# A change to a kernel

A Trainium2 kernel in Tile for eight cores. Each change is traced through the code before it is run; then its result is given, and at the end why.

## The inputs

From the reference program:

~~~python
kernel_name = 'mk_xattn_ffn_d1_seqx_r8_9eff33'
~~~

The reference program's inputs, by name, type and shape, before any split over the cores:

~~~text
x: bfloat16 [4, 256, 256]
ctx_512: bfloat16 [4, 256, 64]
L0_xattn_W0: bfloat16 [8, 64, 32]
L0_xattn_a_self0: bfloat16 [8, 32]
L0_xattn_a_neigh0: bfloat16 [8, 32]
L0_xattn_b0: bfloat16 [8, 32]
L0_xattn_W1: bfloat16 [8, 256, 32]
L0_xattn_a_self1: bfloat16 [8, 32]
L0_xattn_a_neigh1: bfloat16 [8, 32]
L0_xattn_b1: bfloat16 [8, 32]
L0_ffn_attn_norm_w: bfloat16 [256]
L0_ffn_q_w: bfloat16 [2048, 256]
L0_ffn_k_w: bfloat16 [512, 256]
L0_ffn_v_w: bfloat16 [512, 256]
L0_ffn_o_w: bfloat16 [256, 2048]
L0_ffn_q_norm_w: bfloat16 [128]
L0_ffn_k_norm_w: bfloat16 [128]
L0_ffn_ffn_norm_w: bfloat16 [256]
L0_ffn_gate_w: bfloat16 [8, 256]
L0_ffn_wg: bfloat16 [8, 176, 256]
L0_ffn_wu: bfloat16 [8, 176, 256]
L0_ffn_wd: bfloat16 [8, 256, 176]
~~~

## The kernel

This version passes the check below. Parts that the changes do not touch are left out, as marked.

~~~python
import numpy as np
import ml_dtypes
import concourse.bass as bass
from concourse import mybir, dve_ops
from concourse.replica_groups import get_dma_mask_from_physical, logical_to_physical_core_id
from concourse.libnrt import PhysicalAddress
F = mybir.dt.float32
BF = mybir.dt.bfloat16
H16 = mybir.dt.float16
AF = mybir.ActivationFunctionType
ALU = mybir.AluOpType
AX = mybir.AxisListType
def input_shard_spec():
    b = ("core_a", "core_b")
    return {
        "x": (b, "hbm", None),
        "ctx_512": (b, None, None),
        "L0_ffn_q_w": ("hbm", None),
        "L0_ffn_k_w": ("hbm", None),
        "L0_ffn_v_w": ("hbm", None),
        "L0_ffn_o_w": (None, "hbm"),
    }
def _tables():
    freqs = 1.0 / 1000000.0 ** (np.arange(0, 128, 2, dtype=np.float32) / 128)
    ang = np.outer(np.arange(256, dtype=np.float32), freqs).astype(np.float32)
    cos, sin = np.cos(ang), np.sin(ang)
    cT = np.concatenate([cos.T, cos.T], 0)
    sT = np.concatenate([sin.T, sin.T], 0)
    cr = np.concatenate([cos, cos], 1).reshape(2, 128, 128).transpose(1, 0, 2).reshape(128, 256)
    sr = np.concatenate([-sin, sin], 1).reshape(2, 128, 128).transpose(1, 0, 2).reshape(128, 256)
    ident = np.eye(128, dtype=np.float32)
    t = np.arange(128)
    mask = np.where(t[None, :] <= t[:, None], 0.0, -1e30).astype(np.float32)
    iota = np.tile(np.arange(8, dtype=np.float32), (128, 1))
    first = np.concatenate([ident, mask], 1).astype(ml_dtypes.bfloat16)
    return first, np.concatenate([cT, sT, cr, sr, iota], 1).astype(ml_dtypes.bfloat16)
PLAN = [
    ("K0", 0, 0), ("hv", 2, -1), ("K1", 0, 0), ("eps", 2, -1), ("rv", 3, -1), ("ksq0", 1, -1), ("Q0", 0, 2),
    ("kn1", 2, -1), ("Q1", 0, 2), ("kln", 1, -1), ("kn0", 2, -1), ("krope1", 3, -1), ("V", 0, 0), ("kra0", 2, -1),
    ("qcp0", 1, -1), ("ksq1", 1, -1), ("krb0", 2, -1), ("Q2", 0, 2), ("qma0", 2, -1), ("qcp1", 1, -1), ("kd0", 2, -1),
    ("qmb0", 2, -1), ("qcp2", 1, -1), ("krope0", 2, -1), ("qs0", 2, -1), ("ktr0", 0, 0), ("rk1", 3, -1),
    ("qma1", 2, -1), ("Q3", 0, 2), ("kev0", 1, -1), ("qmb1", 2, -1), ("qss0", 0, 2), ("qs1", 2, -1), ("qcp3", 1, -1),
    ("sc0", 0, 0), ("qma2", 2, -1), ("vx", 1, -1), ("kd1", 2, -1), ("sc1", 0, 0), ("qs3", 3, -1), ("mx0", 2, -1),
    ("qss1", 0, 1), ("qn0", 1, -1), ("sc2", 0, 0), ("mx1", 2, -1), ("qn1", 1, -1), ("sc3", 0, 0), ("nm0", 2, -1),
    ("qmb2", 2, -1), ("ex0", 1, -1), ("ktr1", 0, 1), ("mx2", 2, -1), ("nm1", 2, -1), ("mx3", 2, -1), ("kev1", 1, -1),
    ("tr0", 0, 2), ("ex1", 1, -1), ("nm3", 2, -1), ("qs2", 2, -1), ("sc4", 0, 0), ("nm2", 2, -1), ("qma3", 2, -1),
    ("qss2", 0, 1), ("qmb3", 2, -1), ("sc5", 0, 0), ("qn2", 1, -1), ("ae0", 2, -1), ("tr1", 0, 1), ("ex2", 1, -1),
    ("mx5", 2, -1), ("pv0", 0, 2), ("mx4", 2, -1), ("ex3", 1, -1), ("sc6", 0, 0), ("nm5", 2, -1), ("nm4", 2, -1),
    ("ae1", 2, -1), ("tr2", 0, 1), ("ex4", 1, -1), ("rc0", 2, -1), ("mx6", 2, -1), ("sc7", 0, 0), ("ae2", 2, -1),
    ("pv1", 0, 2), ("ex5", 1, -1), ("tr3", 0, 1), ("mx7", 2, -1), ("tr4", 0, 1), ("an0", 2, -1), ("nm7", 2, -1),
    ("ae3", 2, -1), ("pv2", 0, 2), ("nm6", 2, -1), ("ae4", 2, -1), ("tt0", 0, 1), ("ex6", 1, -1), ("rc2", 2, -1),
    ("rc1", 2, -1), ("tr5", 0, 1), ("an1", 2, -1), ("an2", 2, -1), ("ao0", 1, -1), ("pv3", 0, 2), ("ae5", 2, -1),
    ("ex7", 1, -1), ("pv4", 0, 0), ("tt1", 0, 1), ("rc3", 2, -1), ("po0", 0, 0), ("tr6", 0, 1), ("an3", 2, -1),
    ("po1", 0, 0), ("y", 3, -1), ("op0", 0, -1), ("ao1", 2, -1), ("pv5", 0, 2), ("rc4", 2, -1), ("ae6", 2, -1),
    ("tt2", 0, 0), ("tr7", 0, 1), ("op1", 0, -1), ("ao2", 2, -1), ("ae7", 1, -1), ("an4", 2, -1), ("pv6", 0, 2),
    ("tt3", 0, 1), ("rc5", 2, -1), ("op2", 0, -1), ("rc6", 2, -1), ("ao3", 1, -1), ("tt4", 0, 0), ("an6", 2, -1),
    ("ao4", 1, -1), ("an5", 2, -1), ("pde2", 0, 0), ("op3", 0, -1), ("pv7", 0, 2), ("tt5", 0, 1), ("op4", 0, -1),
    ("rc7", 2, -1), ("ao5", 1, -1), ("tt6", 0, 2), ("an7", 2, -1), ("ao6", 1, -1), ("pde1", 0, 0), ("vde1", 2, -1),
    ("vde2", 2, -1), ("tt7", 0, 1), ("op5", 0, -1), ("ao7", 1, -1), ("op6", 0, -1), ("op7", 0, -1),
]
PLAN_E3 = [("pde3", 0, 0), ("vde3", 2, -1)]
PLAN2 = [
    ("hid", 2, -1), ("ha0", 2, -1), ("ha1", 1, -1), ("sq", 2, -1), ("lm", 0, 1), ("pu0", 0, 0), ("mx", 2, -1),
    ("r3", 3, -1), ("pg0", 0, 0), ("ix", 2, -1), ("d2", 2, -1), ("uc0", 1, -1), ("if", 2, -1), ("pu1", 0, 0),
    ("ma", 2, -1), ("xh", 3, -1), ("t1", 1, -1), ("mb", 2, -1), ("pg1", 0, 0), ("th0", 1, -1), ("ms", 2, -1),
    ("md", 2, -1), ("pu2", 0, 0), ("cu", 2, -1), ("uc1", 1, -1), ("us0", 2, -1), ("pg2", 0, 0), ("th1", 1, -1),
    ("pr0", 2, -1), ("pu3", 0, 0), ("us1", 2, -1), ("uc2", 1, -1), ("dl", 2, -1), ("mt0", 0, 2), ("pr1", 2, -1),
    ("th2", 1, -1), ("pg3", 0, 0), ("us2", 2, -1), ("mt1", 0, 2), ("me0", 2, -1), ("t8", 1, -1),
    ("uc3", 1, -1), ("pr2", 2, -1), ("th3", 1, -1), ("ea", 2, -1), ("me1", 2, -1), ("dw0", 0, 1), ("us3", 2, -1),
    ("mt2", 0, 2), ("eb", 2, -1), ("pr3", 2, -1), ("dw1", 0, -1), ("ec", 2, -1), ("me2", 2, -1),
    ("mt3", 0, 2), ("dn", 2, -1), ("dw2", 0, -1), ("dn2", 2, -1), ("me3", 2, -1), ("rd", 2, -1), ("cb", 2, -1),
    ("dw3", 0, -1), ("fo", 2, -1),
]
def kernel(tc, ins, outs):
    nc = tc.nc
    ins = {k: v[tuple(slice(None) for _ in v.shape)] for k, v in ins.items()}
    out = outs[0][:, :, :]
    V, S, G, PE, SP = nc.vector, nc.scalar, nc.gpsimd, nc.tensor, nc.sync
    RG = [list(range(8))]
    t_first, t_rest = _tables()
    const_a = nc.inline_tensor(t_first, name="const_a")
    const_b = nc.inline_tensor(t_rest, name="const_b")
    X = {k.replace("L0_xattn_", "").replace("L0_ffn_", ""): v for k, v in ins.items()}
    with (
        tc.sbuf_pool(name="w", bufs=1) as wp,
        tc.sbuf_pool(name="t", bufs=2) as tp,
        tc.psum_pool(name="ps", bufs=1) as pp,
    ):
        cnt = [0]
        def W(shape, dt=BF, name=None):
            cnt[0] += 1
            return wp.tile(shape, dt, name=name or f"w{cnt[0]}", tag=f"w{cnt[0]}")
        def T(shape, dt, tag, bufs=2):
            return tp.tile(shape, dt, name=tag, tag=tag, bufs=bufs)
        def PZ(shape, dt=F):
            return pp.tile(shape, dt, name="z", tag="z", bufs=4)
        def PB(shape, dt=F):
            return pp.tile(shape, dt, name="b", tag="b", bufs=2)
        def PW(shape, dt=BF):
            return pp.tile(shape, dt, name="wt", tag="wt", bufs=2)
        def PBB(shape):
            return PB(shape, BF)
        def PZ_bf(shape):
            return PZ(shape, BF)
        def ecopy(E, o, i):
            (E.copy if E is S else E.tensor_copy)(o, i)
        S.preload_act_table_set("natural_log_exp_and_others")
        junk = W([128, 256])
        V.memset(junk[:], 0.0)
        ctx = W([128, 2, 128])
        V.memset(ctx[:, :, 64:128], 0.0)
        V.memset(ctx[:, :, 64:65], 1.0)
        W0 = W([128, 8, 32])
        V.memset(W0[64:128], 0.0)
        hsel = W([128, 2], F)
        for arm in tc.SwitchCoreId([mybir.EngineType.DVE]):
            V.memset(hsel[:, 0:1], 1.0 - arm.logical % 2)
            V.memset(hsel[:, 1:2], float(arm.logical % 2))
        SP.dma_start(out=ctx[:, :, 0:64], in_=ins["ctx_512"][0].rearrange("(c p) f -> p c f", p=128))
        ca = W([128, 256])
        S.dma_start(out=ca[:], in_=const_a[:, :])
        ident = ca[:, 0:128]
        maskd = ca[:, 128:256]
        SP.dma_start(out=W0[0:64], in_=X["W0"].rearrange("h f o -> f h o"))
        aas = W([128, 4, 256])
        def aload(eng, i, n, k):
            eng.dma_start(out=aas[0:k, i, :], in_=X[n].flatten().partition_broadcast(k))
        aload(S, 0, "a_self0", 64)
        aload(G, 1, "a_neigh0", 64)
        x_bf = W([128, 256])
        SP.dma_start(out=x_bf[:], in_=ins["x"][0])
        S.dma_start(out=W0[64:65].rearrange("p h o -> p (h o)"), in_=X["b0"].flatten().unsqueeze(0))
        W1 = W([128, 2, 8, 32])
        for c in range(2):
            (S, SP)[c].dma_start(
                out=W1[:, c], in_=X["W1"][:, c * 128 : (c + 1) * 128, :].rearrange("h f o -> f h o")
            )
        aload(G, 2, "a_self1", 128)
        aload(G, 3, "a_neigh1", 128)
        b1 = W([128, 256])
        nws = W([128, 5])
        wkb = W([128, 128])
        cb = W([128, 1032])
        SP.dma_start(out=cb[:], in_=const_b[:, :])
        cT = cb[:, 0:256]
        sT = cb[:, 256:512]
        cr = cb[:, 512:768].rearrange("p (r d) -> p r d", r=2)
        sr = cb[:, 768:1024].rearrange("p (r d) -> p r d", r=2)
        iota8 = cb[:, 1024:1032]
        kw = W([128, 4, 256])
        SP.dma_start(out=kw[:, 0:2], in_=X["k_w"].rearrange("(j p) d -> p j d", p=128))
        SP.dma_start(out=kw[:, 2:4], in_=X["v_w"].rearrange("(j p) d -> p j d", p=128))
        qw = W([128, 8, 256])
        SP.dma_start(out=qw[:], in_=X["q_w"].rearrange("(j p) d -> p j d", p=128))
        ow = W([128, 2, 1024])
        SP.dma_start(out=ow[:], in_=X["o_w"].rearrange("(c p) o -> p c o", p=128))
        SP.dma_start(out=b1[:], in_=X["b1"].flatten().partition_broadcast(128))
        with nc.allow_non_contiguous_dma(reason="small norm weight columns"):
            SP.dma_start(out=nws[:, 0:2], in_=X["attn_norm_w"].rearrange("(c p) -> p c", p=128))
            SP.dma_start(out=nws[:, 4:5], in_=X["q_norm_w"].rearrange("(c p) -> p c", p=128))
            SP.dma_start(out=nws[:, 2:4], in_=X["ffn_norm_w"].rearrange("(c p) -> p c", p=128))
        SP.dma_start(out=wkb[:], in_=X["k_norm_w"].partition_broadcast(128))
        gw = W([8, 256])
        SP.dma_start(out=gw[:], in_=X["gate_w"][:, :])
        wg = W([128, 11, 256])
        SP.dma_start(out=wg[:], in_=X["wg"].flatten_outer_dims().rearrange("(k p) d -> p k d", p=128))
        wu = W([128, 11, 256])
        SP.dma_start(out=wu[:], in_=X["wu"].flatten_outer_dims().rearrange("(k p) d -> p k d", p=128))
        wd = W([128, 2, 8, 176])
        mhalf = W([128, 4], F)
        V.memset(mhalf[:], -0.5)
        eps5 = W([128, 1], F)
        V.memset(eps5[:], 1e-5)
        onec = W([128, 1])
        V.memset(onec[:], 1.0)
        U0 = W([128, 2, 8])
        V.memset(U0[:], 0.0)
        fx = W([128, 2, 8, 33], H16)
        G.memset(fx[:, :, :, 32:33], 1.0)
        fx1 = W([128, 2, 8, 33], H16)
        G.memset(fx1[:, :, :, 32:33], 1.0)
        ev = W([128, 3, 256])
        ev2 = W([128, 4, 256])
        vx = W([128, 2, 2, 129])
        G.memset(vx[:, :, :, 128:129], 1.0)
        avg = W([128, 128])
        G.memset(avg[:], 1.0 / 128)
        U1 = W([128, 2, 2, 8])
        up = W([128, 2, 2, 8, 32], F)
        for i in range(2):
            G.tensor_tensor(
                up[:, i].rearrange("p c h o -> p c (h o)"), W1[:].rearrange("p c h o -> p c (h o)"),
                aas[:, 2 + i, :].unsqueeze(1).to_broadcast([128, 2, 256]), ALU.mult,
            )
        upv = up[:].rearrange("p i c h o -> p (i c h) o")
        for w_ in (16, 8, 4, 2):
            G.tensor_tensor(upv[:, :, 0:w_], upv[:, :, 0:w_], upv[:, :, w_ : 2 * w_], ALU.add)
        u1_done = G.tensor_tensor(
            U1[:].rearrange("p i c h -> p (i c h)"), upv[:, :, 0], upv[:, :, 1], ALU.add
        )
        with tc.issue_after(u1_done.ins):
            G.memset(ev[:], 0.0)
            G.memset(ev2[:], 0.0)
            xm1 = W([128, 256], F)
            G.tensor_scalar(xm1[:], x_bf[:], -1.0, None, ALU.add)
        def rsqrt_act(o, i, bias):
            ln = W([128, o.shape[1]], F)
            S.activation(ln[:], i, AF.Ln, bias=bias)
            S.activation(o, ln[:], AF.Exp, scale=-0.5)
        wkvT = W([128, 2, 512])
        wqT = W([128, 2, 1024])
        owT = W([128, 8, 256])
        wgT = W([128, 2, 1408])
        wuT = W([128, 2, 1408])
        wdT = W([128, 12, 256])
        gT = W([128, 2, 8])
        def tr_kv(c):
            pt = PW([128, 4, 128])
            for j in range(4):
                PE.transpose(pt[:, j, :], kw[:, j, c * 128 : (c + 1) * 128], ident)
            return lambda E: ecopy(E, wkvT[:, c, :], pt[:].rearrange("p j o -> p (j o)"))
        def tr_q(c):
            pt = PW([128, 8, 128])
            for j in range(8):
                PE.transpose(pt[:, j, :], qw[:, j, c * 128 : (c + 1) * 128], ident)
            return lambda E: ecopy(E, wqT[:, c, :], pt[:].rearrange("p j o -> p (j o)"))
        def tr_o(c):
            pt = PW([128, 8, 128])
            for j in range(8):
                PE.transpose(pt[:, j, :], ow[:, c, j * 128 : (j + 1) * 128], ident)
            return lambda E: ecopy(E, owT[:, :, c * 128 : (c + 1) * 128], pt[:])
        def tr_gu(n, PW=PW):
            src, dst = ((wg, wgT), (wu, wuT))[n // 4]
            c = n % 4 // 2
            lo, hi = ((0, 6), (6, 11))[n % 2]
            pt = PW([128, 8, 128])
            for k in range(lo, hi):
                PE.transpose(pt[:, k - lo, :], src[:, k, c * 128 : (c + 1) * 128], ident)
            return lambda E: ecopy(
                E, dst[:, c, lo * 128 : hi * 128], pt[:, 0 : hi - lo, :].rearrange("p k o -> p (k o)")
            )
        wdf = [wd[:, c].rearrange("p e i -> p (e i)") for c in range(2)]
        blocks = [(352 * i + o, w) for i in range(4) for o, w in ((0, 128), (128, 128), (256, 96))]
        def tr_d(i, PW=PW):
            pt = PW([128, 3, 2, 128])
            for k in range(3):
                lo, w = blocks[3 * i + k]
                for c in range(2):
                    PE.transpose(pt[0:w, k, c, :], wdf[c][:, lo : lo + w], ident)
            def ev(E):
                ecopy(E, wdT[:, 3 * i : 3 * i + 2, :], pt[:, 0:2].rearrange("p k c o -> p k (c o)"))
                ecopy(E, wdT[0:96, 3 * i + 2, :], pt[0:96, 2].rearrange("p c o -> p (c o)"))
            return ev
        def tr_g(PW=PW):
            pt = PW([128, 2, 8])
            for c in range(2):
                PE.transpose(pt[:, c, :], gw[:, c * 128 : (c + 1) * 128], ident[0:8, 0:8])
            return lambda E: ecopy(E, gT[:], pt[:])
        def peer(arm, rank):
            ph = logical_to_physical_core_id(arm.logical - arm.logical % 8 + rank, arm.node_id_4)
            pa = PhysicalAddress.from_phys(ph, node_id=arm.node_id_4)
            return pa, get_dma_mask_from_physical(arm.pa.phys, ph)
        def peer_mask(arm, src, dst):
            base_ = arm.logical - arm.logical % 8
            ph = [logical_to_physical_core_id(base_ + r, arm.node_id_4) for r in (src, dst)]
            return get_dma_mask_from_physical(*ph)
        def exchange(full, own):
            with tc.collective(replica_groups=RG, shared_outs=[full[:]], sems=1, alternate_barrier_sems=True) as cc:
                (recv,) = cc.sems
                for arm in tc.SwitchCoreId([mybir.EngineType.Pool]):
                    rank = arm.logical % 8
                    me, m0 = peer(arm, rank)
                    pa, m1 = peer(arm, rank ^ 1)
                    cc.remote_dma_fused(
                        [
                            bass.RemoteDMATransfer(
                                dma_engine_mask=m0 & m1,
                                srcs=[own],
                                dsts=[
                                    bass.Dst(full[:, rank % 2], rid=q.rid, pnc=q.pnc, write_sem=recv.sem)
                                    for q in (pa, me)
                                ],
                            )
                        ]
                    )
                cc.wait_inc(recv, 32, acquire=[full[:]])
        ENG = {mybir.EngineType.PE, mybir.EngineType.Activation, mybir.EngineType.DVE}
        with tc.manual_schedule(engines=ENG):
            def warm(n, k=256):
                if n:
                    ps = PW([128, 256], F)
                    for i in range(n):
                        PE.matmul(ps[:, 0:k], junk[:, 0:128], junk[:, 0:k], start=True, stop=True)
            warm(8)
            ident16 = W([128, 128], H16)
            S.copy(ident16[:], ident)
            cxT = W([128, 2, 128], H16)
            cxo = W([128, 128], H16)
            pt = PB([128, 2, 128], BF)
            for c in range(2):
                PE.transpose(pt[:, c, :], ctx[:, c, :], ident)
            V.tensor_copy(cxT[:], pt[:])
            V.tensor_scalar(cxo[:], cxT[:, 0, :], hsel[:, 0:1], None, ALU.mult)
            V.scalar_tensor_tensor(cxo[:], cxT[:, 1, :], hsel[:, 1:2], cxo[:], ALU.mult, ALU.add)
            warm(10)
            pr = W([128, 2, 256])
            with nc.allow_low_precision("bf16 projection vector"):
                for i in (1, 0):
                    V.tensor_tensor(pr[0:64, i], W0[0:64].rearrange("p h o -> p (h o)"), aas[0:64, i], ALU.mult)
                V.tensor_reduce(
                    U0[0:64].rearrange("p i h -> p (i h)"), pr[0:64].rearrange("p i (h o) -> p (i h) o", h=8), AX.X, ALU.add
                )
            st = W([128, 6], F)
            mv = W([128, 2], F)
            V.bn_stats(st[:], x_bf[:])
            V.bn_aggr(mv[:], st[:])
            rstd = W([128, 1], F)
            Bm = W([128, 256], F)
            class Gat:
                def __init__(g_, U, n, own, every, f, fin):
                    g_.U, g_.n, g_.own, g_.every, g_.f, g_.fin = U, n, own, every, f, fin
                    g_.z, g_.L, g_.nm, g_.p, g_.pt, g_.pT, g_.pv, g_.r, g_.e = ({} for _ in range(9))
                    g_.zs = {}
                def s(g_, g, cs):
                    if g not in g_.z:
                        g_.z[g] = PZ([128, 2, 256])
                    for c in cs:
                        PE.matmul(
                            g_.z[g][:], g_.own[c],
                            g_.U(0, c)[:, 2 * g : 2 * g + 2].unsqueeze(2).to_broadcast([128, 2, 256]),
                            start=(c == 0), stop=False, skip_group_check=True,
                        )
                def w(g_, g):
                    for k in range(2):
                        h = 2 * g + k
                        for c in range(g_.n):
                            PE.matmul(
                                g_.z[g][:, k, :], g_.U(1, c)[:, h : h + 1].to_broadcast([128, 128]), g_.every[c],
                                start=False, stop=False, skip_group_check=True,
                            )
                def relu(g_, g):
                    g_.L[g] = T([128, 2, 256], BF, "gL", 4)
                    S.activation(g_.L[g][:], g_.z[g][:], AF.Relu, scale=4.0)
                def acc(g_, g):
                    PE.matmul(g_.z[g][:], ident, g_.L[g][:], start=False, stop=True, skip_group_check=True)
                def mask(g_, g):
                    z = g_.z[g]
                    g_.zs[g] = [T([128, 256], F, f"gz{k}", 4) for k in range(2)]
                    g_.nm[g] = [T([128, 1], F, f"gnm{k}", 4) for k in range(2)]
                    for k in range(2):
                        V.custom_op(
                            dve_ops.TENSOR_TENSOR_REDUCE_ADD_MIN,
                            out=g_.zs[g][k][:], in0=z[:, k], in1=Bm[:], s0=3.0e38, s1=-0.2, accum_out=g_.nm[g][k][:],
                        )
                def exp(g_, g):
                    g_.p[g] = T([128, 2, 256], H16, "gp", 4)
                    for k in range(2):
                        S.activation(g_.p[g][:, k], g_.zs[g][k][:], AF.Exp, bias=g_.nm[g][k][:], scale=-1.0)
                def tr(g_, g):
                    g_.pt[g] = PB([128, 4, 128], H16)
                    for k in range(2):
                        for c in range(2):
                            PE.transpose(
                                g_.pt[g][:, 2 * k + c, :], g_.p[g][:, k, c * 128 : (c + 1) * 128], ident16[:]
                            )
                def ev(g_, g, E=V):
                    g_.pT[g] = T([128, 4, 128], H16, "gpT", 4)
                    ecopy(E, g_.pT[g][:], g_.pt[g][:])
                def pvm(g_, q):
                    g_.pv[q] = PZ([128, 4, 33])
                    for k in range(4):
                        for c in range(2):
                            PE.matmul(
                                g_.pv[q][:, k, :], g_.pT[2 * q + k // 2][:, 2 * (k % 2) + c, :],
                                g_.f[:, c, 4 * q + k, :], start=(c == 0), stop=(c == 1),
                            )
                def norm(g_, q):
                    pv = g_.pv[q]
                    g_.r[q] = T([128, 128], F, "gr")
                    ri = T([128, 4], F, "gri")
                    V.reciprocal(ri[:], pv[:, :, 32])
                    V.tensor_tensor(
                        g_.r[q][:].rearrange("p (h o) -> p h o", h=4), pv[:, :, 0:32],
                        ri[:].unsqueeze(2).to_broadcast([128, 4, 32]), ALU.mult,
                    )
                def fexp(g_, q):
                    g_.e[q] = T([128, 128], F, "ge")
                    S.activation(g_.e[q][:], g_.r[q][:], AF.Exp)
            hTo = W([128, 2, 128], H16)
            hT2 = W([128, 2, 256], H16)
            hT = hT2[:].rearrange("p r (c n) -> p r c n", c=2)
            rm0, h0t = {}, {}
            a = Gat(
                lambda i, c: U0[:, i, :], 1, [cxo[:]], [cxT[:].rearrange("p c n -> p (c n)")], fx, None
            )
            b_ = Gat(
                lambda i, c: U1[:, i, c, :], 2, [hTo[:, c, :] for c in range(2)],
                [hT[:, :, c, :] for c in range(2)], fx1, None,
            )
            def elu0(q):
                rm0[q] = T([128, 128], F, "grm")
                V.tensor_scalar(rm0[q][:], a.r[q][:], 0.0, -1.0, ALU.max, ALU.add)
            def h0(q):
                h0t[q] = T([128, 128], H16, "h0")
                V.scalar_tensor_tensor(h0t[q][:], a.e[q][:], 1.0, rm0[q][:], ALU.min, ALU.add)
            def h0T(q, E):
                pt = PB([128, 128], H16)
                PE.transpose(pt[:], h0t[q][:], ident16[:])
                ecopy(E, hTo[:, q, :], pt[:])
            pf = PB([128, 2, 256])
            for r in range(2):
                PE.matmul(
                    pf[:, r, :], cxT[:, r, :], W0[:].rearrange("p h o -> p (h o)"), start=True, stop=True,
                    skip_group_check=True,
                )
            S.copy(fx[:, :, :, 0:32], pf[:].rearrange("p r (h o) -> p r h o", h=8))
            rsqrt_act(rstd[:], mv[:, 1:2], eps5[:])
            a.s(0, [0]), a.w(0), a.relu(0), a.s(1, [0]), a.w(1), a.relu(1)
            a.s(2, [0]), a.w(2), a.relu(2), a.acc(0), a.s(3, [0]), a.w(3), a.relu(3), a.acc(1)
            V.tensor_scalar(Bm[:], x_bf[:], mv[:, 0:1], rstd[:], ALU.subtract, ALU.mult)
            V.tensor_scalar(Bm[:], Bm[:], 5e10, -5e10, ALU.mult, ALU.add)
            a.mask(0), a.acc(2), a.acc(3), a.mask(1), a.exp(0), warm(3)
            a.tr(0), a.mask(2), a.exp(1), a.ev(0), warm(2), a.tr(1), a.mask(3)
            a.exp(2), a.ev(1)
            kv0 = tr_kv(0)
            a.tr(2), a.exp(3), a.ev(2), a.pvm(0), a.norm(0), kv0(S)
            kv1 = tr_kv(1)
            a.tr(3), a.fexp(0), a.ev(3), elu0(0), a.pvm(1)
            kv1(S)
            q0 = tr_q(0)
            gu1 = tr_gu(1, PZ_bf)
            a.norm(1), h0(0), a.fexp(1), gu1(S), elu0(1), h0(1), h0T(0, V)
            q1 = tr_q(1)
            h0T(1, V)
            V.memset(wd[:, 0, 0, 0:1], 0.0)
            for c in range(2):
                SP.dma_start(out=wd[:, c], in_=X["wd"][:, c * 128 : (c + 1) * 128, :].rearrange("e p i -> p e i"))
            for g in range(4):
                b_.s(g, [0])
            for g in range(4):
                b_.s(g, [1])
            gu0 = tr_gu(0)
            exchange(hT2, hTo[:].rearrange("p c n -> p (c n)"))
        with tc.manual_schedule(engines=ENG | {mybir.EngineType.Pool}):
            q0(S), q1(V)
            nwsf = W([128, 5], F)
            V.tensor_copy(nwsf[:], nws[:])
            CA = W([128, 2, 128])
            SB = W([128, 2, 128])
            for r_ in range(2):
                V.tensor_tensor(CA[:, r_, :], cr[:, r_, :], wkb[:], ALU.mult)
                V.tensor_tensor(SB[:, r_, 0:64], sr[:, r_, 0:64], wkb[:, 64:128], ALU.mult)
                V.tensor_tensor(SB[:, r_, 64:128], sr[:, r_, 64:128], wkb[:, 0:64], ALU.mult)
            TC = W([128, 256])
            TS = W([128, 256])
            V.tensor_scalar(TC[:], cT, nwsf[:, 4:5], None, ALU.mult)
            V.tensor_scalar(TS[:], sT, nwsf[:, 4:5], None, ALU.mult)
            gu0(V)
            dgh = W([128, 2, 128], H16)
            for r_ in range(2):
                V.tensor_scalar(dgh[:, r_], ident16[:], hsel[:, r_ : r_ + 1], None, ALU.mult)
            x1 = W([128, 256], F)
            st2 = W([128, 2, 6], F)
            def elu1(q):
                rm0[q] = T([128, 128], F, "grm")
                V.scalar_tensor_tensor(
                    rm0[q][:], b_.r[q][:], 0.0, xm1[:, 128 * q : 128 * q + 128], ALU.max, ALU.add
                )
            def h1(q):
                sl = slice(128 * q, 128 * q + 128)
                V.scalar_tensor_tensor(x1[:, sl], b_.e[q][:], 1.0, rm0[q][:], ALU.min, ALU.add)
            b_.w(0), b_.relu(0), b_.w(1), b_.relu(1)
            b_.w(2), b_.acc(0), b_.relu(2)
            b_.w(3), b_.acc(1), b_.relu(3), b_.mask(0), b_.mask(1), b_.acc(2)
            pf = PW([128, 2, 256], F)
            for r in range(2):
                for c in range(2):
                    PE.matmul(
                        pf[:, r, :], hT[:, r, c, :], W1[:, c].rearrange("p h o -> p (h o)"), start=(c == 0), stop=False,
                        skip_group_check=True,
                    )
                PE.matmul(pf[:, r, :], avg[:], b1[:], start=False, stop=True, skip_group_check=True)
            b_.acc(3), b_.exp(0), b_.mask(2), b_.mask(3)
            b_.tr(0), b_.exp(1), b_.ev(0)
            V.tensor_copy(fx1[:, :, :, 0:32], pf[:].rearrange("p r (h o) -> p r h o", h=8))
            o0 = tr_o(0)
            b_.tr(1), b_.exp(2), b_.ev(1)
            gu5 = tr_gu(5, PZ_bf)
            b_.tr(2), b_.exp(3), b_.ev(2), b_.pvm(0), o0(S), b_.norm(0)
            gu2 = tr_gu(2)
            b_.tr(3), b_.fexp(0), b_.ev(3), elu1(0)
            b_.pvm(1), gu2(S), h1(0)
            o1 = tr_o(1)
            ri = T([128, 4], F, "gri")
            V.reciprocal(ri[:], b_.pv[1][:, :, 32])
            V.bn_stats(st2[:, 0], x1[:, 0:128])
            b_.r[1] = T([128, 128], F, "gr")
            V.tensor_tensor(
                b_.r[1][:].rearrange("p (h o) -> p h o", h=4), b_.pv[1][:, :, 0:32],
                ri[:].unsqueeze(2).to_broadcast([128, 4, 32]), ALU.mult,
            )
            b_.fexp(1), gu5(S), elu1(1)
            h1(1)
            o1(S)
            gu3 = tr_gu(3, PZ_bf)
            wb = PB([128, 256])
            for i in range(4):
                PE.matmul(wb[:], junk[:, 0:128], junk[:], start=True, stop=True)
            V.bn_stats(st2[:, 1], x1[:, 128:256])
            mv2 = W([128, 2], F)
            V.bn_aggr(mv2[:], st2[:])
            hc = W([128, 256])
            for c in range(2):
                V.tensor_scalar(
                    hc[:, c * 128 : c * 128 + 128], x1[:, c * 128 : c * 128 + 128], mv2[:, 0:1], None, ALU.subtract
                )
            msg = W([128, 258])
            v2 = W([128, 1], F)
            V.tensor_scalar(v2[:], mv2[:, 1:2], 1.0 + 1e-6, 1e-11, ALU.mult, ALU.add)
            pt = [PB([128, 128], BF) for c in range(2)]
            for c in range(2):
                PE.transpose(pt[c][:], hc[:, c * 128 : (c + 1) * 128], ident)
            V.tensor_copy(msg[:, 256:257], v2[:])
            V.tensor_scalar(msg[:, 0:128], pt[0][:], nwsf[:, 0:1], None, ALU.mult)
            V.tensor_tensor(msg[:, 257:258], v2[:], msg[:, 256:257], ALU.subtract)
            S.activation(msg[:, 128:256], pt[1][:], AF.Copy, scale=nwsf[:, 1:2])
            ry = W([128, 1], F)
            gu3(S)
            rsqrt_act(ry[:], mv2[:, 1:2], eps5[:])
            hm = W([128, 2, 258])
            exchange(hm, msg[:])
            hnT = hm[:, :, 0:256].rearrange("p r (c n) -> p r c n", c=2)
            gu4 = tr_gu(4)
            gu4(V)
            gu6 = tr_gu(6)
            gu7 = tr_gu(7, PZ_bf)
            gu6(V), gu7(V)
            tg = tr_g(PBB)
            de0 = tr_d(0, PZ_bf)
            tg(V), de0(S)
            ksq = W([128, 2, 2], F)
            kln = W([128, 2], F)
            rk = [W([128, 2], F) for g in range(2)]
            ke = W([128, 2], F)
            kn = [W([128, 2, 128]) for g in range(2)]
            kro = W([128, 2, 2, 2, 128])
            km = W([128, 2, 2, 128])
            kT = W([128, 2, 2, 256])
            dg = W([128, 2, 2, 128])
            hv = W([128, 2], F)
            rv = W([128, 2], F)
            epk = W([128, 2], F)
            epq = W([128, 2], F)
            qb = W([128, 8, 256])
            m1 = W([128, 8, 256])
            m2 = W([128, 8, 256])
            qsq = W([128, 8, 256])
            qln = W([128, 2, 8], F)
            rq = W([128, 2, 8], F)
            AT = W([128, 8, 256])
            y = W([128, 256], H16)
            ps = {}
            def engine(e):
                return {0: PE, 1: S, 2: V, 3: G}[e]
            def alloc(t, shape, dt=F):
                return (PZ, PB, PW)[t](shape, dt)
            def op_hv(n, E, t):
                V.tensor_tensor(hv[:], hm[:, :, 256], hm[:, :, 257], ALU.add)
            def op_eps(n, E, t):
                V.tensor_scalar(epk[:], hv[:], 1e-6, None, ALU.mult)
                V.tensor_scalar(epq[:], hv[:], 128e-6, None, ALU.mult)
            def op_rv(n, E, t):
                G.tensor_tensor(rv[:], hv[:], mhalf[:, 0:2], ALU.pow)
            def op_K(g, E, t):
                ps["K", g] = alloc(t, [128, 2, 128])
                for r_ in range(2):
                    for c in range(2):
                        PE.matmul(
                            ps["K", g][:, r_], hnT[:, r_, c, :], wkvT[:, c, 128 * g : 128 * g + 128], start=(c == 0),
                            stop=(c == 1), skip_group_check=True,
                        )
            def op_V(n, E, t):
                ps["V"] = alloc(t, [128, 2, 256])
                for r_ in range(2):
                    for c in range(2):
                        PE.matmul(
                            ps["V"][:, r_], hnT[:, r_, c, :], wkvT[:, c, 256:512], start=(c == 0), stop=(c == 1),
                            skip_group_check=True,
                        )
            def op_vx(n, E, t):
                for r_ in range(2):
                    S.activation(
                        vx[:, r_, :, 0:128], ps["V"][:, r_].rearrange("p (g d) -> p g d", g=2), AF.Copy,
                        scale=rv[:, r_ : r_ + 1],
                    )
            def op_ksq(g, E, t):
                for r_ in range(2):
                    sq = T([128, 128], BF, "ksq")
                    S.activation(sq[:], ps["K", g][:, r_], AF.Square, accum_out=ksq[:, g, r_ : r_ + 1])
            def op_kln(n, E, t):
                for r_ in range(2):
                    S.activation(
                        kln[:, r_ : r_ + 1], ksq[:, 0, r_ : r_ + 1], AF.Ln, bias=epk[:, r_ : r_ + 1], scale=1.0 / 128
                    )
                S.activation(rk[0][:], kln[:], AF.Exp, scale=-0.5)
            def op_rk(n, E, t):
                G.tensor_scalar(ke[:], ksq[:, 1], 1.0 / 128, None, ALU.mult)
                G.tensor_tensor(ke[:], ke[:], epk[:], ALU.add)
                G.tensor_tensor(rk[1][:], ke[:], mhalf[:, 0:2], ALU.pow)
            def ksrc(g):
                return kn[g][:]
            def op_kra(g, E, t):
                E.tensor_tensor(kro[:, 0, :, g], ksrc(g), CA[:], ALU.mult)
                E.tensor_tensor(km[:, :, g, 0:64], ksrc(g)[:, :, 64:128], SB[:, :, 0:64], ALU.mult)
                E.tensor_tensor(km[:, :, g, 64:128], ksrc(g)[:, :, 0:64], SB[:, :, 64:128], ALU.mult)
            def op_krb(g, E, t):
                E.tensor_tensor(kro[:, 0, :, g], kro[:, 0, :, g], km[:, :, g], ALU.add)
            def op_krope(g, E, t):
                if g:
                    op_kra(g, E, t), op_krb(g, E, t)
                E.tensor_copy(kro[:, 1, :, g, 0:64], kro[:, 0, :, g, 64:128])
                E.tensor_scalar(kro[:, 1, :, g, 64:128], kro[:, 0, :, g, 0:64], -1.0, None, ALU.mult)
            def op_kd(g, E, t):
                for r_ in range(2):
                    E.tensor_scalar(dg[:, g, r_], ident, rk[g][:, r_ : r_ + 1], None, ALU.mult)
            def op_kn(g, E, t):
                ecopy(E, kn[g][:], ps["K", g][:])
            def op_ktr(g, E, t):
                pt = ps["ktr", g] = alloc(t, [128, 2, 256])
                for v_ in range(2):
                    for r_ in range(2):
                        PE.matmul(
                            pt[:, v_, r_ * 128 : r_ * 128 + 128], kro[:, v_, r_, g, :], dg[:, g, r_], start=True, stop=True,
                            skip_group_check=True,
                        )
            def op_kev(g, E, t):
                ecopy(E, kT[:, :, g, :], ps["ktr", g][:])
            def op_Q(j2, E, t):
                pq = ps["Q", j2] = alloc(t, [128, 2, 256])
                for jj in range(2):
                    j = 2 * j2 + jj
                    for c in range(2):
                        PE.matmul(
                            pq[:, jj, :], wqT[:, c, j * 128 : (j + 1) * 128], hnT[:, :, c, :],
                            start=(c == 0), stop=(c == 1),
                        )
            def op_qcp(j2, E, t):
                S.copy(qb[:, 2 * j2 : 2 * j2 + 2], ps["Q", j2][:])
            def op_qma(j2, E, t, m=m1, tab=TC):
                js = slice(2 * j2, 2 * j2 + 2)
                E.tensor_tensor(m[:, js], qb[:, js], tab[:].unsqueeze(1).to_broadcast([128, 2, 256]), ALU.mult)
            def op_qmb(j2, E, t):
                op_qma(j2, E, t, m2, TS)
            def op_qs(j2, E, t):
                js = slice(2 * j2, 2 * j2 + 2)
                if E is S:
                    S.activation(qsq[:, js], qb[:, js], AF.Square)
                else:
                    E.tensor_tensor(qsq[:, js], qb[:, js], qb[:, js], ALU.mult)
            def heads(n):
                return range(2 * n, 2 * n + 2) if n < 2 else range(4, 8)
            def op_qss(n, E, t):
                pt = ps["qss", n] = alloc(t, [128, 2, len(heads(n))])
                for i, j in enumerate(heads(n)):
                    for r_ in range(2):
                        PE.matmul(
                            pt[:, r_, i : i + 1], qsq[:, j, r_ * 128 : (r_ + 1) * 128], onec[:], start=True, stop=True,
                            skip_group_check=True,
                        )
            def op_qn(n, E, t):
                js = slice(heads(n)[0], heads(n)[-1] + 1)
                for r_ in range(2):
                    S.activation(qln[:, r_, js], ps["qss", n][:, r_], AF.Ln, bias=epq[:, r_ : r_ + 1])
                S.activation(rq[:, :, js], qln[:, :, js], AF.Exp, scale=-0.5)
            def op_sc(j, E, t):
                g = j // 4
                sc = ps["sc", j] = alloc(t, [128, 384])
                for v_, m in enumerate((m1, m2)):
                    PE.matmul(sc[:, 0:128], m[:, j, 0:128], kT[:, v_, g, 0:128], start=(v_ == 0), stop=False)
                PE.matmul(sc[:, 0:128], ident, maskd, start=False, stop=True)
                for v_, m in enumerate((m1, m2)):
                    PE.matmul(
                        sc[:, 128:384], m[:, j, 128:256], kT[:, v_, g, :], start=(v_ == 0), stop=False,
                        skip_group_check=True,
                    )
                PE.matmul(sc[:, 256:384], ident, maskd, start=False, stop=True, skip_group_check=True)
            def op_mx(j, E, t):
                mx = ps["mx", j] = T([128, 2], F, "amx", 8)
                V.tensor_reduce(mx[:, 0:1], ps["sc", j][:, 0:128], AX.X, ALU.max)
                V.tensor_reduce(mx[:, 1:2], ps["sc", j][:, 128:384], AX.X, ALU.max)
            def op_nm(j, E, t):
                nb = ps["nb", j] = T([128, 2], F, "anb", 8)
                V.scalar_tensor_tensor(nb[:], ps["mx", j][:], -1.0, rq[:, :, j], ALU.mult, ALU.mult)
            def op_ex(j, E, t):
                p = ps["p", j] = T([128, 384], BF, "ap", 4)
                for r_, (lo, hi) in enumerate(((0, 128), (128, 384))):
                    S.activation(
                        p[:, lo:hi], ps["sc", j][:, lo:hi], AF.Exp, bias=ps["nb", j][:, r_ : r_ + 1],
                        scale=rq[:, r_, j : j + 1],
                    )
            def op_tr(j, E, t):
                pt = ps["tr", j] = alloc(t, [128, 3, 128], BF)
                for a_ in range(3):
                    PE.transpose(pt[:, a_, :], ps["p", j][:, a_ * 128 : (a_ + 1) * 128], ident)
            def op_ae(j, E, t):
                ps["pT", j] = T([128, 3, 128], BF, "apT", 4)
                ecopy(E, ps["pT", j][:], ps["tr", j][:])
            def op_pv(j, E, t):
                g = j // 4
                pT = ps["pT", j]
                pv = ps["pv", j] = alloc(t, [128, 2, 129])
                for r_, a_, sb, st_, sp_ in ((0, 0, 0, True, True), (1, 1, 0, True, False), (1, 2, 1, False, True)):
                    PE.matmul(
                        pv[:, r_, :], pT[:, a_, :], vx[:, sb, g, :], start=st_, stop=sp_, skip_group_check=True
                    )
            def op_rc(j, E, t):
                ps["zi", j] = T([128, 2], F, "azi", 8)
                V.reciprocal(ps["zi", j][:], ps["pv", j][:, :, 128])
            def op_an(j, E, t):
                ps["on", j] = T([128, 2, 128], BF, "aon", 4)
                V.tensor_tensor(
                    ps["on", j][:], ps["pv", j][:, :, 0:128], ps["zi", j][:].unsqueeze(2).to_broadcast([128, 2, 128]),
                    ALU.mult,
                )
            def op_tt(j, E, t):
                pt = ps["tt", j] = alloc(t, [128, 2, 128], BF)
                for r_ in range(2):
                    PE.transpose(pt[:, r_, :], ps["on", j][:, r_, :], ident)
            def op_ao(j, E, t):
                ecopy(E, AT[:, j], ps["tt", j][:].rearrange("p r q -> p (r q)"))
            def op_po(r_, E, t):
                ps["po", r_] = alloc(t, [128, 256])
            def op_op(j, E, t):
                for r_ in range(2):
                    PE.matmul(
                        ps["po", r_][:], AT[:, j, r_ * 128 : (r_ + 1) * 128], owT[:, j, :], start=(j == 0), stop=(j == 7),
                    )
            def op_y(n, E, t):
                G.tensor_scalar(y[:], x1[:], mv2[:, 0:1], ry[:], ALU.subtract, ALU.mult)
            def op_pgu(n, E, t):
                ps["gu", n] = tr_gu(n, lambda sh: alloc(t, sh, BF))
            def op_vgu(n, E, t):
                ps["gu", n](E)
            def op_pde(n, E, t):
                ps["de", n] = tr_d(n, lambda sh: alloc(t, sh, BF))
            def op_vde(n, E, t):
                ps["de", n](E)
            def op_ptg(n, E, t):
                ps["tg"] = tr_g(lambda sh: alloc(t, sh, BF))
            def op_vtg(n, E, t):
                ps["tg"](E)
            def run(plan, prefix, table):
                for name, e, t in plan:
                    key, n = (name[:-1], int(name[-1])) if name[-1].isdigit() else (name, 0)
                    table[prefix + key](n, engine(e), t)
# ... lines 756 to 806 left out
            def x_hid(n, E, t):
                V.tensor_tensor(hid[:], hp[:], orecv[:], ALU.add)
            def x_pde(n, E, t):
                ps["de", n] = tr_d(n, lambda sh: alloc(t, sh, BF))
            def x_vde(n, E, t):
                ps["de", n](E)
            def x_sq(n, E, t):
                V.tensor_tensor_reduce(hsq[:], hid[:], hid[:], 1.0 / 256, 1e-6, ALU.mult, ALU.add, vs[:])
            def x_ha(c, E, t):
                if E is S:
                    S.activation(h2T[:, c, :], ht[c][:], AF.Copy, scale=nwsf[:, 2 + c : 3 + c])
                else:
                    V.tensor_scalar(h2T[:, c, :], ht[c][:], nwsf[:, 2 + c : 3 + c], None, ALU.mult)
            def x_r(n, E, t):
                G.tensor_tensor(r3[:], vs[:], mhalf[:, 0:1], ALU.pow)
            def x_xh(n, E, t):
                G.tensor_tensor(xh[:], x1[:], hid[:], ALU.add)
            def x_lm(n, E, t):
                ps["lm"] = alloc(t, [128, 8])
                for c in range(2):
                    PE.matmul(ps["lm"][:], h2T[:, c, :], gT[:, c, :], start=(c == 0), stop=(c == 1))
            def x_mx(n, E, t):
                V.max(mx8[:], ps["lm"][:])
            def x_d(n, E, t):
                V.tensor_scalar(d2[:], mx8[:, 0:1], mx8[:, 1:2], 0.5, ALU.subtract, ALU.mult)
            def x_dl(n, E, t):
                V.tensor_scalar(dl[:], ps["lm"][:], mx8[:, 0:1], 0.5, ALU.subtract, ALU.mult)
            def x_t(n, E, t):
                o, i = (t1, d2) if n == 1 else (tn, dl)
                S.activation(o[:], i[:], AF.Tanh, scale=r3[:])
            def x_ix(n, E, t):
                V.max_index(ix8[:], mx8[:], ps["lm"][:])
            def x_if(n, E, t):
                V.tensor_copy(ixf[:], ix8[:, 0:2])
            def x_ma(n, E, t):
                V.tensor_scalar(mkA[:], iota8, ixf[:, 0:1], None, ALU.is_equal)
            def x_mb(n, E, t):
                V.tensor_scalar(mkB[:], iota8, ixf[:, 1:2], None, ALU.is_equal)
            def x_ms(n, E, t):
                V.tensor_tensor(mks[:], mkA[:], mkB[:], ALU.add)
            def x_md(n, E, t):
                V.tensor_tensor(mkd[:], mkA[:], mkB[:], ALU.subtract)
            def x_cu(n, E, t):
                V.scalar_tensor_tensor(cu[:], mkd[:], t1[:], mks[:], ALU.mult, ALU.add)
            def x_ea(n, E, t):
                V.tensor_scalar(omt[:], tn[:], -1.0, 1.0, ALU.mult, ALU.add)
            def x_eb(n, E, t):
                V.reciprocal(omt[:], omt[:])
            def x_ec(n, E, t):
                V.scalar_tensor_tensor(ex[:], tn[:], 1.0, omt[:], ALU.add, ALU.mult, accum_out=Zr[:])
            def x_dn(n, E, t):
                if n == 2:
                    V.tensor_scalar(den[:], den[:], 1e-9, 2.0, ALU.mult, ALU.add)
                else:
                    V.tensor_scalar(den[:], t1[:], 1.0, Zr[:], ALU.add, ALU.mult)
            def x_rd(n, E, t):
                V.reciprocal(rden[:], den[:])
            def x_cb(n, E, t):
                V.tensor_tensor(rr[:], rden[:], r3[:], ALU.mult)
            def x_pg(i, E, t, key="pg", wT=wgT):
                pt = ps[key, i] = alloc(t, [128, 352])
                for c in range(2):
                    PE.matmul(pt[:], h2T[:, c, :], wT[:, c, sl[i]], start=(c == 0), stop=(c == 1))
            def x_pu(i, E, t):
                x_pg(i, E, t, "pu", wuT)
            def x_th(i, E, t):
                S.activation(gm[:, sl[i]], ps["pg", i][:], AF.Silu, scale=r3[:])
            def x_uc(i, E, t):
                ecopy(E, ur[:, sl[i]], ps["pu", i][:])
                ps["ur", i] = True
            def experts(i):
                for e_ in (2 * i, 2 * i + 1):
                    yield e_ - 2 * i, slice(176 * e_, 176 * e_ + 176), cu[:, e_ : e_ + 1]
            def x_up(i, E, t):
                for k, es, w in experts(i):
                    S.activation(uc[:, es], ps["pu", i][:, 176 * k : 176 * k + 176], AF.Copy, scale=w)
                ps["ur", i] = True
            def x_us(i, E, t):
                for k, es, w in experts(i):
                    V.tensor_scalar(uc[:, es], ur[:, es], w, None, ALU.mult)
            def x_pr(i, E, t):
                if ("ur", i) in ps:
                    V.tensor_tensor(act[:, sl[i]], gm[:, sl[i]], uc[:, sl[i]], ALU.mult)
                else:
                    for k, es, w in experts(i):
                        V.scalar_tensor_tensor(
                            act[:, es], ps["pu", i][:, 176 * k : 176 * k + 176], w, gm[:, es], ALU.mult, ALU.mult
                        )
            def x_mt(i, E, t):
                pt = ps["mt", i] = alloc(t, [128, 3, 128], BF)
                for k in range(3):
                    lo, w = blocks[3 * i + k]
                    PE.transpose(pt[0:w, k, :], act[:, lo : lo + w], ident)
            def x_me(i, E, t):
                ps["aT", i] = T([128, 3, 128], BF, "aT", 4)
                ecopy(E, ps["aT", i][:, 0:2], ps["mt", i][:, 0:2])
                ecopy(E, ps["aT", i][0:96, 2], ps["mt", i][0:96, 2])
            def x_dw(i, E, t):
                if i == 0:
                    ps["pd"] = alloc(t, [128, 256])
                for k in range(3):
                    w = blocks[3 * i + k][1]
                    PE.matmul(
                        ps["pd"][:], ps["aT", i][0:w, k, :], wdT[0:w, 3 * i + k, :], start=(i == 0 and k == 0),
                        stop=(i == 3 and k == 2),
                    )
            def x_fo(n, E, t):
                V.scalar_tensor_tensor(fo[:], ps["pd"][:], rr[:], xh[:], ALU.mult, ALU.add)
# ... lines 915 to 942 left out
~~~

## The check

Each version is built for the chip and then run in the instruction-level simulator with its race detector on. The run must end, and the outputs must be finite and agree with the reference within bounds. A version can fail by a data race, a semaphore race, a deadlock, NaN or inf, wrong values, a read of memory that it has not written, or a refusal by the build. The simulator fills memory that was never written with NaN and refuses most reads of bytes that still belong to an earlier tile. Tile gives a tile its slot at its first write; tiles of one tag take their slots in the order in which the code first writes them, while other ready work may be reordered; a deadlock over slots is found when the kernel is built.

## Change 1, to the kernel above

~~~diff
--- before.py
+++ after.py
@@ -46,17 +46,18 @@
     ("tr0", 0, 2), ("ex1", 1, -1), ("nm3", 2, -1), ("qs2", 2, -1), ("sc4", 0, 0), ("nm2", 2, -1), ("qma3", 2, -1),
     ("qss2", 0, 1), ("qmb3", 2, -1), ("sc5", 0, 0), ("qn2", 1, -1), ("ae0", 2, -1), ("tr1", 0, 1), ("ex2", 1, -1),
     ("mx5", 2, -1), ("pv0", 0, 2), ("mx4", 2, -1), ("ex3", 1, -1), ("sc6", 0, 0), ("nm5", 2, -1), ("nm4", 2, -1),
-    ("ae1", 2, -1), ("tr2", 0, 1), ("ex4", 1, -1), ("rc0", 2, -1), ("mx6", 2, -1), ("sc7", 0, 0), ("ae2", 2, -1),
-    ("pv1", 0, 2), ("ex5", 1, -1), ("tr3", 0, 1), ("mx7", 2, -1), ("tr4", 0, 1), ("an0", 2, -1), ("nm7", 2, -1),
-    ("ae3", 2, -1), ("pv2", 0, 2), ("nm6", 2, -1), ("ae4", 2, -1), ("tt0", 0, 1), ("ex6", 1, -1), ("rc2", 2, -1),
-    ("rc1", 2, -1), ("tr5", 0, 1), ("an1", 2, -1), ("an2", 2, -1), ("ao0", 1, -1), ("pv3", 0, 2), ("ae5", 2, -1),
-    ("ex7", 1, -1), ("pv4", 0, 0), ("tt1", 0, 1), ("rc3", 2, -1), ("po0", 0, 0), ("tr6", 0, 1), ("an3", 2, -1),
-    ("po1", 0, 0), ("y", 3, -1), ("op0", 0, -1), ("ao1", 2, -1), ("pv5", 0, 2), ("rc4", 2, -1), ("ae6", 2, -1),
-    ("tt2", 0, 0), ("tr7", 0, 1), ("op1", 0, -1), ("ao2", 2, -1), ("ae7", 1, -1), ("an4", 2, -1), ("pv6", 0, 2),
-    ("tt3", 0, 1), ("rc5", 2, -1), ("op2", 0, -1), ("rc6", 2, -1), ("ao3", 1, -1), ("tt4", 0, 0), ("an6", 2, -1),
-    ("ao4", 1, -1), ("an5", 2, -1), ("pde2", 0, 0), ("op3", 0, -1), ("pv7", 0, 2), ("tt5", 0, 1), ("op4", 0, -1),
-    ("rc7", 2, -1), ("ao5", 1, -1), ("tt6", 0, 2), ("an7", 2, -1), ("ao6", 1, -1), ("pde1", 0, 0), ("vde1", 2, -1),
-    ("vde2", 2, -1), ("tt7", 0, 1), ("op5", 0, -1), ("ao7", 1, -1), ("op6", 0, -1), ("op7", 0, -1),
+    ("ae1", 2, -1), ("tr2", 0, 1), ("ex4", 1, -1), ("rc0", 2, -1), ("mx6", 2, -1), ("sc7", 0, 0), ("pde0", 0, 0),
+    ("ae2", 2, -1), ("pv1", 0, 2), ("ex5", 1, -1), ("tr3", 0, 1), ("mx7", 2, -1), ("tr4", 0, 1), ("an0", 2, -1),
+    ("nm7", 2, -1), ("ae3", 2, -1), ("pv2", 0, 2), ("nm6", 2, -1), ("ae4", 2, -1), ("tt0", 0, 1), ("ex6", 1, -1),
+    ("rc2", 2, -1), ("rc1", 2, -1), ("tr5", 0, 1), ("an1", 2, -1), ("an2", 2, -1), ("ao0", 1, -1), ("pv3", 0, 2),
+    ("ae5", 2, -1), ("ex7", 1, -1), ("pv4", 0, 0), ("tt1", 0, 1), ("rc3", 2, -1), ("po0", 0, 0), ("tr6", 0, 1),
+    ("an3", 2, -1), ("po1", 0, 0), ("y", 3, -1), ("op0", 0, -1), ("ao1", 2, -1), ("pv5", 0, 2), ("rc4", 2, -1),
+    ("ae6", 2, -1), ("tt2", 0, 0), ("tr7", 0, 1), ("op1", 0, -1), ("ao2", 2, -1), ("ae7", 1, -1), ("vde0", 1, -1),
+    ("an4", 2, -1), ("pv6", 0, 2), ("tt3", 0, 1), ("rc5", 2, -1), ("op2", 0, -1), ("rc6", 2, -1), ("ao3", 1, -1),
+    ("tt4", 0, 0), ("an6", 2, -1), ("ao4", 1, -1), ("an5", 2, -1), ("pde2", 0, 0), ("op3", 0, -1), ("pv7", 0, 2),
+    ("tt5", 0, 1), ("op4", 0, -1), ("rc7", 2, -1), ("ao5", 1, -1), ("tt6", 0, 2), ("an7", 2, -1), ("ao6", 1, -1),
+    ("pde1", 0, 0), ("vde1", 2, -1), ("vde2", 2, -1), ("tt7", 0, 1), ("op5", 0, -1), ("ao7", 1, -1), ("op6", 0, -1),
+    ("op7", 0, -1),
 ]
 PLAN_E3 = [("pde3", 0, 0), ("vde3", 2, -1)]
 PLAN2 = [
@@ -433,6 +434,7 @@
             q1 = tr_q(1)
             h0T(1, V)
             V.memset(wd[:, 0, 0, 0:1], 0.0)
+            q0(S), q1(V)
             for c in range(2):
                 SP.dma_start(out=wd[:, c], in_=X["wd"][:, c * 128 : (c + 1) * 128, :].rearrange("e p i -> p e i"))
             for g in range(4):
@@ -442,7 +444,6 @@
             gu0 = tr_gu(0)
             exchange(hT2, hTo[:].rearrange("p c n -> p (c n)"))
         with tc.manual_schedule(engines=ENG | {mybir.EngineType.Pool}):
-            q0(S), q1(V)
             nwsf = W([128, 5], F)
             V.tensor_copy(nwsf[:], nws[:])
             CA = W([128, 2, 128])
@@ -536,8 +537,7 @@
             gu7 = tr_gu(7, PZ_bf)
             gu6(V), gu7(V)
             tg = tr_g(PBB)
-            de0 = tr_d(0, PZ_bf)
-            tg(V), de0(S)
+            tg(V)
             ksq = W([128, 2, 2], F)
             kln = W([128, 2], F)
             rk = [W([128, 2], F) for g in range(2)]
~~~

### Trace

1. The diff, hunk by hunk.
 - PLAN: `("pde0", 0, 0)` is inserted after `sc7` (PE, PSUM tag "z", 4 slots). `("vde0", 1, -1)` is inserted after `ae7` (ScalarE, reads that "z" tile, writes `wdT[:, 0:3]`). The other entries keep their order and are only rewrapped.
 - `q0(S), q1(V)` moves from the start of the second manual block to a place before the `wd` loads in the first (tag "wt", 2 slots; `wqT`).
 - `de0 = tr_d(0, PZ_bf)` and `de0(S)` are removed from the stretch before the plan; `tg(V)` stays.

2. The second hunk: does the earlier `q0(S), q1(V)` break the "wt" rotation? `q0 = tr_q(0)` and `q1 = tr_q(1)` fill the two "wt" slots, each [128,8,128] bf16, 2 KiB, one bank. The next "wt" tile is `gu0 = tr_gu(0)`, still written after. It needs one of the two copies; `q0`'s on ScalarE depends only on the eight transposes of `qw` and now stands sooner. `q1(V)` follows `h0T(1, V)` and the memset of `wd`. Nothing that feeds `tr_q` comes from later VectorE work: the operands are `qw`, loaded by SP, and `ident`. The destination `wqT` is first read by `op_Q`. This closes with no new wait that points backwards.

3. Does the move disturb `exchange(hT2, ...)`? Its source `hTo` is written by `h0T(0, V)` and `h0T(1, V)`, both still ahead of the two copies. The copies add time, not dependencies. Closed.

4. The fourth hunk: who now writes `wdT` rows for `i = 0` before `x_dw(0)` reads `wdT[0:w, k, :]`? `op_vde(0)` runs `ps["de", 0](S)`, and its two copies write `wdT[:, 0:2]` and `wdT[0:96, 2]`. The names resolve: `"pde0"` splits into key `pde` and `n = 0`, and `op_pde` stores `ps["de", 0]` from `tr_d(0, ...)`. The third block has w = 96, and only partitions 0:96 are written and read. The shape [128,3,2,128] bf16 is 1536 bytes, within one bank. ScalarE may read PSUM and write SBUF. Closed, provided `vde0` is reached.

5. The first hunk: which "z" tiles are alive as the plan goes on? First writes on PE under tag "z" (third field 0): K0, K1, V, ktr0, sc0 to sc7, then pde0, pv4, the two `po` tiles, tt2, tt4, pde2, pde1.
 `op_po` only calls `alloc`; it writes nothing. The slots of `po0` and `po1` are therefore taken by `op0`, whose loop writes `ps["po", 0]` and then `ps["po", 1]`. That still precedes `tt2`: PE order is `op0`, `pv5`, `tt2`, `tr7`, `op1`.

6. Can `pde0` itself get a slot? After `sc7` the four slots hold sc4, sc5, sc6 and sc7. `sc4` is freed by `ex4`, which needs `nm4` and `mx4`, both listed before `sc7` and fed by PE work before it. So `pde0` takes sc4's slot. Then `pv4` takes sc5's after `ex5`; PE work before `pv4` suffices, since `ex5` needs only sc5, mx5 and nm5. `op0` takes the slots of sc6 and sc7 after `ex6` and `ex7`; those need `nm6` and `nm7`, reached on VectorE before anything that depends on `op0`. So far all moves.

7. State at `tt2`, slots by hand:
 - slot 1: pde0, readers `vde0`;
 - slot 2: pv4, readers `rc4` and `an4`;
 - slot 3: po0, accumulating from `op0` (start at j = 0) to `op7` (stop at j = 7);
 - slot 4: po1, the same.
 All four are occupied. `tt2` is `("tt2", 0, 0)`, so it needs a fifth. Which of the four can be freed before `tt2`?

8. Slot 1, through `vde0`. ScalarE order near there is `ex7`, `ae7`, `vde0`, `ao3`. `op_ae(7)` reads `ps["tr", 7]`, written by `("tr7", 0, 1)`. On PE `tr7` stands directly after `tt2`. Taking the written order as kept on PE, `tr7` cannot pass a `tt2` that waits. With the written order kept on ScalarE as well, `vde0` cannot pass `ae7`. The chain is tt2 waits for vde0, vde0 for ae7, ae7 for tr7, tr7 for tt2: a closed cycle.

9. Slot 2, through `an4`. VectorE order is `an3`, `ao1`, `rc4`, `ae6`, `ao2`, `an4`. `("ao2", 2, -1)` copies `ps["tt", 2]`, which `tt2` writes. The written order is taken as kept on VectorE as well, so `an4` cannot pass `ao2`. The chain is tt2 waits for an4, an4 for ao2, ao2 for tt2: a second closed cycle.

10. Slots 3 and 4. `op1` through `op7` follow `tt2` on PE, and `op2` itself needs `AT[:, 2]` from `ao2`. Neither `po` tile can end before `tt2`.

11. Is the issue order perhaps loosened, so that `vde0` goes ahead of `ae7`? At that point `vde0` needs only `pde0`, so a scheduler free to pick ready work could place it earlier and open the cycle. The plan blocks name PE, Activation, DVE and Pool in `manual_schedule(engines=ENG | {mybir.EngineType.Pool})`, and PLAN lists an explicit engine for each step, which indicates that the written order stands on those engines. The line that calls `run(PLAN, ...)` is among the lines left out; whether it is inside such a block is not printed, though `op_` definitions stand within it.

12. Test against the version before the change: there `pde0` was written before K0 and copied by `de0(S)` ahead of the plan. At `tt2` only pv4, po0 and po1 were live, one slot was free, and tt2 took it. `tt4` then followed `ao2`, which frees tt2, and `an4`. So the old plan fits in exactly four slots at this point, and the added tile uses up the only spare one.

13. Later places: `pde2` and `pde1` take "z" after `tt4` with pv4 and tt2 already freed; `vde0` would have been done by then. They raise nothing new, and the first stop stays at `tt2`.

14. Weighing. The `q0`/`q1` move and the `wdT` renaming both close. The remaining finding is the "z" tag: `pde0` stays alive across `op0` into `tt2`, and each of the four holders waits on work behind `tt2`. With the written order kept it holds on every timing, and it is met before any output exists. The forecast is a slot deadlock, found when the kernel is built.

Verdict before the run: it deadlocks (chance of passing: 10 in 100).

### Result

The version deadlocked.

~~~text
concourse.bass_interp.DeadlockException: Deadlock detected!
Tile z_3137 (needed by I-3138, InstMatmult from kernel.py::728) is waiting for a slot of tag 'z' (without tag= or offset=, a tile's tag is its name) of pool 'ps' (bufs=4); all of that tag's slots are held by z_3039, z_3108, z_3117, z_3124.
If the tiles on a line above must be live at the same time, raise bufs= for their tag or give some of them another tag.
Core 0, ins I-3139, InstMatmult from kernel.py::728 deadlocked waiting for instruction I-3138, InstMatmult from kernel.py::728 to start in instruction I-3139
Core 0, ins I-3141, InstMatmult from kernel.py::704 deadlocked waiting for instruction I-3139, InstMatmult from kernel.py::728 to start in instruction I-3141
Core 0, ins I-3142, InstMatmult from kernel.py::704 deadlocked waiting for instruction I-3141, InstMatmult from kernel.py::704 to start in instruction I-3142
Core 0, ins I-3143, InstMatmult from kernel.py::704 deadlocked waiting for instruction I-3142, InstMatmult from kernel.py::704 to start in instruction I-3143
Core 0, ins I-3144, InstMatmult from kernel.py::735 deadlocked waiting for instruction I-3143, InstMatmult from kernel.py::704 to start in instruction I-3144
Core 0, ins I-3145, InstMatmult from kernel.py::735 deadlocked waiting for instruction I-3144, InstMatmult from kernel.py::735 to start in instruction I-3145
Core 0, ins I-3146, InstTensorCopy from kernel.py::107 deadlocked waiting for instruction I-3138, InstMatmult from kernel.py::728 to complete in instruction I-3146
Core 0, ins I-3146, InstTensorCopy from kernel.py::107 deadlocked waiting for instruction I-3139, InstMatmult from kernel.py::728 to complete in instruction I-3146
Core 0, ins I-3148, InstTensorCopy from kernel.py::107 deadlocked waiting for instruction I-3142, InstMatmult from /
~~~

## Trying a fix

Steps 7 to 10 found this. `z_3137` is `tt2`'s tile; its holders `z_3039`, `z_3108`, `z_3117`, `z_3124` are `pde0`, `pv4`, `po0`, `po1`. I-3138 and I-3139 (line 728) are `tt2`, I-3141 to I-3143 (line 704) `tr7`. The message is cut. `vde0` must precede `ae7`.

~~~diff
--- before.py
+++ after.py
@@ -51,7 +51,7 @@
     ("nm7", 2, -1), ("ae3", 2, -1), ("pv2", 0, 2), ("nm6", 2, -1), ("ae4", 2, -1), ("tt0", 0, 1), ("ex6", 1, -1),
     ("rc2", 2, -1), ("rc1", 2, -1), ("tr5", 0, 1), ("an1", 2, -1), ("an2", 2, -1), ("ao0", 1, -1), ("pv3", 0, 2),
-    ("ae5", 2, -1), ("ex7", 1, -1), ("pv4", 0, 0), ("tt1", 0, 1), ("rc3", 2, -1), ("po0", 0, 0), ("tr6", 0, 1),
+    ("ae5", 2, -1), ("ex7", 1, -1), ("vde0", 1, -1), ("pv4", 0, 0), ("tt1", 0, 1), ("rc3", 2, -1), ("po0", 0, 0), ("tr6", 0, 1),
     ("an3", 2, -1), ("po1", 0, 0), ("y", 3, -1), ("op0", 0, -1), ("ao1", 2, -1), ("pv5", 0, 2), ("rc4", 2, -1),
-    ("ae6", 2, -1), ("tt2", 0, 0), ("tr7", 0, 1), ("op1", 0, -1), ("ao2", 2, -1), ("ae7", 1, -1), ("vde0", 1, -1),
+    ("ae6", 2, -1), ("tt2", 0, 0), ("tr7", 0, 1), ("op1", 0, -1), ("ao2", 2, -1), ("ae7", 1, -1),
     ("an4", 2, -1), ("pv6", 0, 2), ("tt3", 0, 1), ("rc5", 2, -1), ("op2", 0, -1), ("rc6", 2, -1), ("ao3", 1, -1),
     ("tt4", 0, 0), ("an6", 2, -1), ("ao4", 1, -1), ("an5", 2, -1), ("pde2", 0, 0), ("op3", 0, -1), ("pv7", 0, 2),
~~~

On ScalarE `vde0` now follows `ex7`, which needs only work ahead of `tt2`, and `pde0` is already written. Its slot is then free for `tt2`, while `pv4`, `po0` and `po1` hold the other three. `tt4` takes pv4's or tt2's slot after `an4` or `ao2`, as before the change. No tile or byte is added. The remaining risk is a later fault hidden by the deadlock, in the moved `q0`/`q1` copies or the left-out lines; it looks small. Chance of passing: 93 in 100.

The patched version passed the check.

The run confirms that `vde0` after `ex7` cures the fault; the patched version was not run on a chip. The patch keeps every part of the change and adds no wait beyond the order of the queue; it gives up only copying `pde0` after `ae7`. "`vde0` must precede `ae7`" is too strong: by the printed plan, `tr7` ahead of `tt2` would also let `ae7` and `vde0` finish, which no run tested.

## Why change 1 failed

The rule that decides the case comes from the message and from the settled account of Tile: a tile gets its slot at its first write, and that write waits while all slots of its tag are held. With the written order kept on each engine, a slot helps a waiting write only if its last reader stands behind nothing that needs that write. Before the change, `de0(S)` stood ahead of the plan, which left one "z" slot free for `tt2`.

On a chip. The build stops while the instructions are being ordered, so no program exists and nothing reaches a chip.

The trace in hindsight. The forecast was right. Steps 7 to 10 decided it: each of the four holders at `tt2` was closed off by work behind it. Step 12's account of the old plan agrees with the plan's order. Step 6 says that `ex5` needs only sc5, mx5 and nm5. It also reads `rq`, written by `qn2`, and needs an "ap" slot, freed by `tr1`. The PE work behind both stands ahead of `pv4`, so the conclusion of that step holds.

Step 11 rested on left-out lines: the call of `run` for PLAN is not printed, and the fixed order was inferred from `manual_schedule`. The result bears that inference out, since `vde0` was not moved ahead of `ae7`, and moving that one entry in PLAN was enough to pass. Steps 2 to 4, on `q0(S), q1(V)` and `wdT`, agree with the patched version, which keeps both moves and passes; neither was tested alone.

To carry over. When a step that fills or reads a pooled tile is moved or added in a hand-ordered plan, count the tag's live tiles at each first write that it can affect. Where all slots are held, follow the holders' last uses through their engines' orders and their inputs: at least one holder must be able to finish without the write that waits.
